# A change to a kernel

A Trainium2 kernel in Tile for eight cores. Each change is traced through the code before it is run; then its result is given, and at the end why.

## The inputs

From the reference program:

~~~python
kernel_name = 'mk_adj_ffn_d1_adj_r2_b35186'
~~~

The reference program's inputs, by name, type and shape, before any split over the cores:

~~~text
x: bfloat16 [10000, 128]
adj: bfloat16 [10000, 10000]
L0_gnn_item_feat: bfloat16 [10000, 128]
L0_gnn_W_item: bfloat16 [128, 128]
L0_gnn_b_item: bfloat16 [128]
L0_gnn_W_user: bfloat16 [128, 128]
L0_gnn_b_user: bfloat16 [128]
L0_ffn_Wg: bfloat16 [128, 8]
L0_ffn_bg: bfloat16 [8]
L0_ffn_bias: bfloat16 [8]
L0_ffn_W1: bfloat16 [8, 128, 256]
L0_ffn_b1: bfloat16 [8, 256]
L0_ffn_W2: bfloat16 [8, 256, 128]
L0_ffn_b2: bfloat16 [8, 128]
~~~

## The kernel

This version passes the check below.

~~~python
from contextlib import ExitStack
import concourse.tile as tile
from concourse import bass, mybir
from concourse.expressions import smax
from concourse.libnrt import CoreAddress, get_dma_mask_from_physical, logical_to_physical_core_id
BF = mybir.dt.bfloat16
F32 = mybir.dt.float32
U32 = mybir.dt.uint32
ACTF = mybir.ActivationFunctionType
ALU = mybir.AluOpType
POOL, SP = mybir.EngineType.Pool, mybir.EngineType.SP
R = 1264
PRE = 112
QW = 2496
Q3 = 8720
N = 10000
EPS = 1e-5
GROUPS = [[0], [1, 2], [3, 4], [5, 6], [7, 8], [9]]
LAST = len(GROUPS) - 1
FOLD = LAST + 1 - 1
ON_ACT = [8, 8, 8, 8, 0, 0]
CHAIN = [-1.0, 2.7, -0.4, 3.9, 7.7, 8.2]
EXPERT = [-0.2, 3.7, 0.4, 6.9, 8.8, 10.8]
MAIN = [0.0, 1.0, 2.0, 3.0, 4.0, 2.2, 7.4, 8.0, 6.9, 8.9]
GRAIN = 0.05
RELU_V = [1] * len(GROUPS)
SUM_P = [0] * len(GROUPS)
UNITS = [(0, 10), (10, 10), (20, 10), (30, 10)]
class Task:
    def __init__(self, name, engines, fn, deps=(), acq=None, rel=(), prio=0.0):
        self.name, self.engines, self.fn, self.deps = name, engines, fn, [d for d in deps if d is not None]
        self.acq, self.rel, self.prio = acq, rel, prio
        self.start = self.end = self.engine = None
HOP = {"DMA": 1.4}
TICK, SPARE = 3.4, 0.7
def list_schedule(tasks, slots, free):
    slots = {k: [0.0] * n for k, n in slots.items()}
    joint, users, left, ready = {}, {}, {}, []
    def arm(t):
        at = {e: 0.0 for e in t.engines}
        for d in t.deps:
            for e in at:
                at[e] = max(at[e], d.end + (0.0 if d.engine in ("PE", "DMA") and d.engine in at else HOP.get(d.engine, 0.2)))
        ready.append((t, at))
    for t in tasks:
        left[t] = len(t.deps)
        for d in t.deps:
            users.setdefault(d, []).append(t)
        if not t.deps:
            arm(t)
    order = []
    while ready:
        best = None
        for item in ready:
            t, at = item
            if t.acq:
                if not slots[t.acq]:
                    continue
                slot = min(slots[t.acq])
            else:
                slot = 0.0
            for e, dur in t.engines.items():
                st = max(at[e], slot, free.get(e, 0.0))
                key = (round((st + (dur if len(t.engines) > 1 else 0.0)) / GRAIN), t.prio, st)
                if best is None or key < best[0]:
                    best = (key, item, e, st, st + dur)
        assert best, [t.name for t, _ in ready][:10]
        _, item, e, st, end = best
        t = item[0]
        ready.remove(item)
        t.start, t.end, t.engine = st, end, e
        free[e] = end
        if t.acq:
            slots[t.acq].remove(min(slots[t.acq]))
        for pool, group, n in t.rel:
            done = joint.setdefault(group, [])
            done.append(end + 0.15)
            if len(done) == n:
                slots[pool].append(max(done))
        order.append(t)
        for u in users.get(t, ()):
            left[u] -= 1
            if not left[u]:
                arm(u)
    assert len(order) == len(tasks)
    order.sort(key=lambda t: t.start)
    return order
def idle(order, first):
    pe = [t for t in order if t.engine == "PE"]
    gaps = {None: pe[0].start - first}
    for a, b in zip(pe, pe[1:]):
        near = sum(max(0.0, min(t.end, a.end + TICK) - max(t.start, a.end - TICK)) for t in pe)
        if b.start - a.end > 0.25 and near < 2 * TICK * SPARE:
            gaps[a] = 0.6 * (b.start - a.end)
    return gaps
def input_shard_spec():
    return {}
def kernel(tc, ins, outs):
    import numpy as np
    nc = tc.nc
    adj, x, F = ins["adj"], ins["x"], ins["L0_gnn_item_feat"]
    out = outs[0]
    pid_a = nc.gpsimd.partition_id()
    rowA = nc.gpsimd.snap(pid_a * R, min_val=0, max_val=7 * R)
    rowPA = nc.gpsimd.snap(smax(pid_a * R - PRE, 0), min_val=0, max_val=7 * R - PRE)
    with ExitStack() as es:
        cpool = es.enter_context(tc.sbuf_pool(name="const", bufs=1))
        apool = es.enter_context(tc.sbuf_pool(name="adjp", bufs=6))
        tpool = es.enter_context(tc.sbuf_pool(name="tp", bufs=5))
        wpool = es.enter_context(tc.sbuf_pool(name="work", bufs=4))
        hpool = es.enter_context(tc.sbuf_pool(name="hid", bufs=4))
        ypool = es.enter_context(tc.sbuf_pool(name="ysum", bufs=2))
        ps_g = es.enter_context(tc.psum_pool(name="psg", bufs=2))
        ps_h = es.enter_context(tc.psum_pool(name="psh", bufs=2))
        ps_y = es.enter_context(tc.psum_pool(name="psy", bufs=2))
        ps_m = es.enter_context(tc.psum_pool(name="psm", bufs=2))
        es.enter_context(tc.manual_schedule())
        def C(shape, dt, name):
            return cpool.tile(shape, dt, name=name)
        table = np.zeros((128, 144), dtype=mybir.dt.np(BF))
        table[:, 0:128] = np.eye(128)
        table[:, 128:144] = np.tile(np.arange(8, dtype=np.float32), (128, 1)).view(mybir.dt.np(BF))
        tab_d = nc.inline_tensor(table, name="table_d")
        tab = C([128, 144], BF, "tab")
        ident, iota = tab[:, 0:128], tab[:, 128:144].bitcast(F32)
        xt = C([128, 10, 128], BF, "xt")
        edge = [C([128, 4, 640], BF, f"edge{q}") for q in range(4)]
        w2 = C([128, 2, 128], BF, "w2")
        ft = C([128, 40, 260], BF, "ft")
        bib = C([3, 128], BF, "bib")
        sT = C([3, 10, 128], BF, "sT")
        zer = C([128, 130], BF, "zer")
        brow = C([8, 256], BF, "brow")
        b2 = C([8, 128], BF, "b2")
        b1r = C([128, 2048], BF, "b1r")
        wg = C([128, 8], BF, "wg")
        gb2 = C([128, 2, 8], BF, "gb2")
        gb = C([128, 8], F32, "gb")
        W1 = C([128, 8, 256], BF, "W1")
        W2 = C([128, 8, 256], BF, "W2")
        mhalf = C([128, 10], F32, "mhalf")
        nc.gpsimd.memset(mhalf[:], -0.5)
        nc.vector.memset(ft[:, :, 0:2], 1.0)
        nc.vector.memset(ft[:, :, 258:260], 1.0)
        nc.vector.memset(ft[96:120, 20, :], 0.0)
        nc.vector.memset(sT[:], 1.0)
        nc.vector.memset(zer[:], 0.0)
        nc.vector.memset(b1r[:], 0.0)
        recv = [C([128, 7, len(g) * 128], BF, f"recv{i}") for i, g in enumerate(GROUPS[:-1])] + [C([PRE // 4, 7, 4, 128], BF, "recvl")]
        def urows(t):
            if t == 9:
                return (rowP, 1, 128)
            js = next(js for js in GROUPS if t in js)
            return (rowN + js[0] * 128 + t - js[0], len(js), 128)
        def load_f(q):
            b0, nb = UNITS[q]
            for a in range(4):
                n = 9 if (q == 3 and a < 3) else nb
                c0 = a * QW + b0 * 64 if (a < 3 or b0 < 20) else Q3 + (b0 - 20) * 64
                k = int(a == 3 and b0 == 20)
                nc.sync.dma_start(out=ft[32 * a:32 * a + 32, b0 + k:b0 + n, 2:258],
                                  in_=F[c0 + 64 * k:c0 + n * 64, :].rearrange("(b i t) d -> i b (t d)", i=32, t=2))
                if k:
                    nc.sync.dma_start(out=ft[120:128, b0, 2:258], in_=F[c0 + 48:c0 + 64, :].rearrange("(i t) d -> i (t d)", t=2))
        chunks = {}
        def load_part(t, q, w):
            at = apool.tile([128, 4, 1280], BF, name="at") if w == 2 else edge[q]
            r0, step, cnt = urows(t)
            for k in range(w):
                chunks[t, q + k] = at[:, :, 640 * k:640 * k + 640]
            for a in range(4):
                n = w * 640 - (64 if (q + w == 4 and a < 3) else 0)
                c0 = a * QW + q * 640 if (a < 3 or q < 2) else Q3 + (q - 2) * 640
                src = adj[bass.ds(r0, 128, step=step) if step > 1 else bass.ds(r0, 128), c0:c0 + n]
                nc.sync.dma_start(out=at[32 * a:32 * a + 32, :, 0:n], in_=src.rearrange("(u n) j -> u n j" if t == 9 else "(n u) j -> u n j", u=32),
                                  cond=(pid > 0) if t == 9 else None)
        load_f(0)
        pid = nc.sync.partition_id()
        rowN = nc.sync.snap(pid * R, min_val=0, max_val=7 * R)
        rowP = nc.sync.snap(smax(pid * R - PRE, 0), min_val=0, max_val=7 * R - PRE)
        nc.gpsimd.dma_start(out=tab[:], in_=tab_d[:, :])
        nc.gpsimd.dma_start(out=w2[:, 0, :], in_=ins["L0_gnn_W_item"][:, :])
        nc.gpsimd.dma_start(out=w2[:, 1, :], in_=ins["L0_gnn_W_user"][:, :])
        pos = 0
        while pos < 9:
            n = len(next(js for js in GROUPS if pos in js))
            m = n
            while pos + m < 9 and [pos + m + k for k in range(n)] in GROUPS:
                m += n
            src = x[bass.ds(rowA + pos * 128, 128 * m), :]
            if n == 1:
                nc.gpsimd.dma_start(out=xt[:, pos:pos + m, :], in_=src.rearrange("(g p) d -> p g d", p=128))
            else:
                nc.gpsimd.dma_start(out=xt[:, pos:pos + m, :].rearrange("p (g j) d -> p g (j d)", j=n), in_=src.rearrange("(g p j) d -> p g (j d)", p=128, j=n))
            pos += m
        nc.gpsimd.dma_start(out=xt[:, 9, :], in_=x[bass.ds(rowPA, 128), :].rearrange("(u n) d -> n u d", n=4))
        nc.gpsimd.dma_start(out=bib[0:2], in_=ins["L0_gnn_b_item"][None, :].broadcast_to([2, 128]))
        nc.gpsimd.dma_start(out=bib[2:3], in_=ins["L0_gnn_b_user"][None, :])
        nc.gpsimd.dma_start(out=wg[:], in_=ins["L0_ffn_Wg"][:, :])
        nc.gpsimd.dma_start(out=gb2[:, 0, :], in_=ins["L0_ffn_bg"][None, :].broadcast_to([128, 8]))
        nc.gpsimd.dma_start(out=gb2[:, 1, :], in_=ins["L0_ffn_bias"][None, :].broadcast_to([128, 8]))
        nc.gpsimd.dma_start(out=brow[:], in_=ins["L0_ffn_b1"][:, :])
        nc.gpsimd.dma_start(out=b2[:], in_=ins["L0_ffn_b2"][:, :])
        b1 = ins["L0_ffn_b1"][:, :]
        nc.gpsimd.dma_start(out=b1r[0:2, 0:2047], in_=bass.AP(b1.tensor, b1.offset, [[1, 2], [1, 2047]]))
        WT = C([128, 2, 128], BF, "WT")
        p = ps_m.tile([128, 2, 128], BF, name="m_ps")
        for i in range(2):
            nc.tensor.transpose(p[:, i, :], w2[:, i, :], ident)
        nc.scalar.copy(out=WT[:], in_=p[:])
        b1T = C([128, 2, 8], F32, "b1T")
        xnT = C([128, 10, 128], BF, "xnT")
        def norm_stats(src, js, tag):
            nt = len(js)
            st = wpool.tile([128, nt, 6], F32, name=f"st{tag}")
            mv = wpool.tile([128, nt, 2], F32, name=f"mv{tag}")
            for i, j in enumerate(js):
                nc.vector.bn_stats(out=st[:, i, :], in_=src(j))
            for i in range(nt):
                nc.vector.bn_aggr(out=mv[:, i, :], in_=st[:, i, :])
            ev = nc.vector if nt == 1 else nc.gpsimd
            ev.tensor_scalar(out=mv[:, :, 1:2], in0=mv[:, :, 1:2], scalar1=EPS, scalar2=None, op0=ALU.add)
            return mv
        def norm_rs(mv, nt, tag, power_only=False):
            rs = wpool.tile([128, nt, 2], F32, name=f"rs{tag}")
            nc.gpsimd.tensor_tensor(out=rs[:, :, 0:1], in0=mv[:, :, 1:2], in1=mhalf[:, 0:nt].unsqueeze(2), op=ALU.pow)
            if power_only:
                return rs
            nc.gpsimd.tensor_scalar(out=mv[:, :, 0:1], in0=mv[:, :, 0:1], scalar1=-1.0, scalar2=None, op0=ALU.mult)
            nc.gpsimd.tensor_tensor(out=rs[:, :, 1:2], in0=mv[:, :, 0:1], in1=rs[:, :, 0:1], op=ALU.mult)
            return rs
        def normalise(src, js, rs, tag):
            xn = wpool.tile([128, len(js), 128], BF, name=f"xn{tag}")
            for i, j in enumerate(js):
                nc.scalar.activation(out=xn[:, i, :], in_=src(j), func=ACTF.Identity, bias=rs[:, i, 1:2], scale=rs[:, i, 0:1])
            return xn
        tasks = []
        def task(name, engines, fn, deps=(), acq=None, rel=(), prio=0.0):
            t = Task(name, engines, fn, deps, acq, rel, prio)
            tasks.append(t)
            return t
        def mm(n):
            return (n / 1.95 + 2.5) / 1000
        cc = es.enter_context(tc.collective(replica_groups=[list(range(8))], shared_outs=[r[:] for r in recv], sems=len(GROUPS)))
        Ts = {}
        def transposes(t, q):
            at = chunks[t, q]
            T = tpool.tile([128, 10, 4, 64], BF, name="T")
            nb = 9 if q == 3 else 10
            nc.vector.transpose(T[:, 0:nb].rearrange("p b n u -> p n b u").bitcast(U32),
                                at[:, :, 0:nb * 64].rearrange("p n (b u) -> p n b u", u=64).bitcast(U32))
            if q == 3:
                nc.vector.transpose(T[96:128, 9].bitcast(U32), at[96:128, :, 576:640].bitcast(U32))
            Ts[t, q] = T
        Gs, summing = {}, [None]
        def open_sum(t):
            Gs[t] = ps_g.tile([128, 130], F32, name="G")
            nc.tensor.matmul(Gs[t][:], lhsT=zer[:, 0:128], rhs=zer[:], start=True, stop=False)
            summing[0] = t
        def keep_warm(us):
            t = summing[0]
            if t is None and "last" in Gs:
                for _ in range(int(us / 0.068)):
                    nc.tensor.matmul(Gs["last"][:], lhsT=zer[:, 0:128], rhs=zer[:], start=True, stop=True)
            elif t is not None:
                for _ in range(int(us / 0.068)):
                    nc.tensor.matmul(Gs[t][:], lhsT=zer[:, 0:128], rhs=zer[:], start=False, stop=False)
        def matmuls(t, q, half):
            T = Ts[t, q]
            if q == 0 and half == 0 and t not in Gs:
                open_sum(t)
            G = Gs[t]
            for b in range(5 * half, 5 * half + 5):
                p0 = 96 if (q == 3 and b == 9) else 0
                v = T[p0:128, b].rearrange("p n (u t) -> p (n u) t", t=2)
                last = q == 3 and b == 9
                nc.tensor.matmul(G[:, 0:129], lhsT=v[:, :, 0], rhs=ft[p0:128, 10 * q + b, 1:130], start=False, stop=False)
                nc.tensor.matmul(G[:, 1:130], lhsT=v[:, :, 1], rhs=ft[p0:128, 10 * q + b, 130:259], start=False, stop=last)
                if last:
                    summing[0] = None
        arrive, fload = {}, {}
        wload = None
        def load_w():
            nc.sync.dma_start(out=W1[:], in_=ins["L0_ffn_W1"][:, :, :].rearrange("e d h -> d e h"))
            nc.sync.dma_start(out=W2[:], in_=ins["L0_ffn_W2"][:, :, :].rearrange("e (p c) d -> p e (c d)", c=2))
        prev = None
        for t in range(10):
            w = 1 if t in (0, 9) else 2
            for q in range(0, 4, w):
                prev = task(f"load{t}.{q}", {"DMA": 1.98 * w + (0.0 if t else (0.9, 0.5, 0.0, 0.0)[q])}, lambda t=t, q=q, w=w: load_part(t, q, w), [prev], acq=f"edge{q}" if w == 1 else "at", prio=MAIN[t])
                for k in range(w):
                    arrive[t, q + k] = prev
                if t == 0 and q:
                    prev = fload[q] = task(f"F{q}", {"DMA": 1.98}, lambda q=q: load_f(q), [prev])
            if t == 1:
                prev = wload = task("W", {"DMA": 3.2}, load_w, [prev])
        small = {}
        at_ = None
        for n, dur in (("tab", 0.0), ("w2", 1.4), ("x0", 1.3), ("x2", 1.1), ("x8", 1.2), ("x9", 0.7), ("bi", 0.6), ("bu", 0.5), ("wg", 0.7), ("gb", 1.0), ("b1", 0.5), ("b2", 1.0), ("b1r", 0.5)):
            at_ = small[n] = task(n, {"SW": dur}, lambda: None, [at_])
        lnT = {}
        for js in ([0], [1, 2], [3, 4, 5, 6], [7, 8, 9]):
            d, n = {}, len(js)
            def st(js=js, d=d):
                d["mv"] = norm_stats(lambda j: xt[:, j, :], js, "a")
            def rs(js=js, d=d):
                d["rs"] = norm_rs(d["mv"], len(js), "a")
            def no(js=js, d=d):
                d["xn"] = normalise(lambda j: xt[:, j, :], js, d["rs"], "a")
            def tr(js=js, d=d):
                d["p"] = ps_m.tile([128, len(js), 128], BF, name="m_ps")
                for i in range(len(js)):
                    nc.tensor.transpose(d["p"][:, i, :], d["xn"][:, i, :], ident)
            def cp(js=js, d=d):
                nc.scalar.copy(out=xnT[:, js[0]:js[-1] + 1, :], in_=d["p"][:])
            a = task("ln", {"DVE": 0.36 + 0.235 * n}, st, [small["x0" if js[-1] < 2 else "x2" if js[-1] < 8 else "x9"]], prio=js[0])
            a = task("ln", {"POOL": 0.86 + 0.16 * n}, rs, [a], prio=js[0])
            a = task("ln", {"ACT": 0.39 * n}, no, [a], prio=js[0])
            a = task("ln", {"PE": mm(128) * n}, tr, [a], acq="m", prio=js[0])
            a = task("ln", {"ACT": 0.06 + 0.1 * n}, cp, [a], rel=[("m", ("ln", js[0]), 1)], prio=js[0])
            for j in js:
                lnT[j] = a
        bt = {}
        def b1a():
            bt["p"] = ps_m.tile([128, 2, 8], BF, name="m_ps")
            for k in range(2):
                nc.tensor.transpose(bt["p"][:, k, :], brow[:, k:256:2], ident[0:8, 0:8])
        def b1b():
            nc.scalar.copy(out=b1T[:], in_=bt["p"][:])
        b1t = task("b1", {"PE": 0.05}, b1a, [small["b1"]], acq="m")
        b1t = task("b1", {"ACT": 0.1}, b1b, [b1t], rel=[("m", "b1", 1)])
        gbt = task("gb", {"DVE": 0.07}, lambda: nc.vector.tensor_add(out=gb[:], in0=gb2[:, 0, :], in1=gb2[:, 1, :]), [small["gb"]])
        gsum, drained = {}, {}
        def drain(t):
            gt = gsum[t] = wpool.tile([128, 130], BF, name=f"gt{t % 2}")
            nc.scalar.copy(out=gt[:], in_=Gs[t][:])
        ptr = pmm = None
        for t in range(10):
            for q in range(4):
                w = 1 if t in (0, 9) else 2
                rel = [(f"edge{q}" if w == 1 else "at", ("at", t, q // w), w)]
                ptr = task(f"TR{t}.{q}", {"DVE": 1.40 if q < 3 else 1.47}, lambda t=t, q=q: transposes(t, q), [arrive[t, q], ptr], acq="T", rel=rel, prio=MAIN[t])
                for h in range(2):
                    pmm = task(f"MM{t}.{q}.{h}", {"PE": 10 * mm(129)}, lambda t=t, q=q, h=h: matmuls(t, q, h), [ptr, pmm, fload.get(q)],
                               acq="G" if q + h == 0 else None, rel=[("T", ("T", t, q), 1)] if h else [], prio=MAIN[t])
            drained[t] = task(f"DR{t}", {"ACT": 0.40}, lambda t=t: drain(t), [pmm], rel=[("G", ("G", t), 1)], prio=MAIN[t] - 2)
        sent = {}
        def store(g, home, tgt, queue):
            total = sum(bin(get_dma_mask_from_physical(logical_to_physical_core_id(home[0] + q, home[1]), tgt)).count("1") for q in range(1, 8))
            cc.wait_inc(cc.sems[g], total * (4 if g == LAST else 1), acquire=[recv[g][:]])
            js = GROUPS[g]
            if g < LAST:
                store_rows(R + 128 * js[0], 7, 128 * len(js), recv[g][:], queue)
            else:
                store_rows(R - PRE, 7, 512, recv[g][:].rearrange("p r n d -> p r (n d)"), queue)
        def store_rows(r0, n, w, src, queue):
            base = out[r0:N, :]
            dst = bass.AP(base.tensor, base.offset, [[w, src.shape[0]], [R * 128, n], [1, w]])
            queue.dma_start(out=dst, in_=src)
        def exchange(g, o):
            sent[g] = o
            late = g >= LAST - 1
            for arm in tc.SwitchCoreId([POOL, SP] if late else [POOL], n=128):
                r = arm.logical % 8
                home = arm.logical - r
                tgt = logical_to_physical_core_id(home, arm.node_id_4)
                if r:
                    peer = CoreAddress.from_physical(tgt)
                    mask = get_dma_mask_from_physical(arm.pa.phys, tgt)
                    pieces = [(recv[g][:, r - 1, :], o[:].rearrange("p j d -> p (j d)"))]
                    if g == LAST:
                        pieces = [(recv[g][:, r - 1, n, :], o[32 * n:32 * n + PRE // 4, 0, :]) for n in range(4)]
                    for dst, src in pieces:
                        cc.remote_dma(dst, src, remote_sem=cc.sems[g], pid=peer.pnc, routing_id=peer.rid, dma_engine_mask=mask)
                else:
                    queue = nc.sync if late else nc.gpsimd
                    if g == 0:
                        cc.wait_entry_barrier(synchronizes=[recv[0][:]])
                    js = GROUPS[g]
                    if g < LAST:
                        rows = out[128 * js[0]:128 * (js[-1] + 1), :]
                        queue.dma_start(out=rows.rearrange("(p j) d -> p j d", j=len(js)), in_=o[:])
                    for q in ([g - 1] if g else []) + ([g] if g == LAST else []):
                        store(q, (home, arm.node_id_4), tgt, queue)
        def post(g, before):
            js = GROUPS[g]
            nt = len(js)
            U = nt * 128
            pr, pe = CHAIN[g], EXPERT[g]
            na = ON_ACT[g]
            final = na == 0
            fold = g >= FOLD
            d = {"acc": 0}
            W = wpool.tile
            c128 = mm(128) * nt
            def psum(shape, dt):
                d["p"] = ps_m.tile(shape, dt, name="m_ps")
                return d["p"]
            def p1a():
                p = psum([128, 2, nt, 128], BF)
                for i, t in enumerate(js):
                    nc.tensor.transpose(p[:, 0, i, :], gsum[t][:, 1:129], ident)
                for i, t in enumerate(js):
                    nc.tensor.transpose(p[0:2, 1, i, :], gsum[t][:, 0:130:129], ident)
            def p1b():
                d["gT"] = W([128, nt, 128], BF, name="gT")
                nc.scalar.copy(out=d["gT"][:], in_=d["p"][:, 0])
                nc.scalar.copy(out=sT[0:2, js[0]:js[-1] + 1, :], in_=d["p"][0:2, 1])
            def p2a():
                p = psum([128, nt, 128], F32)
                for i, t in enumerate(js):
                    nc.tensor.matmul(p[:, i, :], lhsT=xnT[:, t, :], rhs=WT[:, 1, :], start=True, stop=False)
                    nc.tensor.matmul(p[:, i, :], lhsT=sT[:, t, :], rhs=bib[:], start=False, stop=False)
                    nc.tensor.matmul(p[:, i, :], lhsT=d["gT"][:, i, :], rhs=WT[:, 0, :], start=False, stop=True)
            def p2c():
                d["z"] = W([128, nt, 128], F32, name="z")
                nc.scalar.activation(out=d["z"][:], in_=d["p"][:], func=ACTF.Relu)
            def p2d():
                d["x1"] = W([128, nt, 128], F32, name="x1")
                nc.gpsimd.tensor_add(out=d["x1"][:], in0=d["z"][:], in1=xt[:, js[0]:js[-1] + 1, :])
            def p2e():
                d["mv"] = norm_stats(lambda i: d["x1"][:, i, :], list(range(nt)), "b")
            def p2b():
                d["x1"] = W([128, nt, 128], F32, name="x1")
                nc.vector.scalar_tensor_tensor(out=d["x1"][:], in0=d["p"][:], scalar=0.0, in1=xt[:, js[0]:js[-1] + 1, :], op0=ALU.max, op1=ALU.add)
                d["mv"] = norm_stats(lambda i: d["x1"][:, i, :], list(range(nt)), "b")
            def p3a():
                d["rs"] = norm_rs(d["mv"], nt, "b", final)
            def p3b():
                if not final:
                    d["xn2"] = normalise(lambda i: d["x1"][:, i, :], list(range(nt)), d["rs"], "b")
                    return
                d["xn2"] = W([128, nt, 128], BF, name="xnb")
                for i in range(nt):
                    nc.vector.tensor_scalar(out=d["xn2"][:, i, :], in0=d["x1"][:, i, :], scalar1=d["mv"][:, i, 0:1], scalar2=d["rs"][:, i, 0:1],
                                            op0=ALU.subtract, op1=ALU.mult)
            def p4a():
                p = psum([128, nt, 128], BF)
                for i in range(nt):
                    nc.tensor.transpose(p[:, i, :], d["xn2"][:, i, :], ident)
            def p4b():
                d["xT2"] = W([128, nt, 128], BF, name="xT2")
                nc.scalar.copy(out=d["xT2"][:], in_=d["p"][:])
            def p5a():
                p = psum([128, nt, 8], F32)
                for i in range(nt):
                    nc.tensor.matmul(p[:, i, :], lhsT=d["xT2"][:, i, :], rhs=wg[:], start=True, stop=True)
            def choose():
                I8 = d["I8"]
                cb = d["cb"] = W([128, 2, nt, 8], F32, name="cb")
                nc.vector.tensor_tensor(out=cb[:], in0=iota.unsqueeze(1).unsqueeze(1).broadcast_to([128, 2, nt, 8]),
                                        in1=I8[:, :, 0:2].rearrange("p n q -> p q n").unsqueeze(3).broadcast_to([128, 2, nt, 8]), op=ALU.is_equal)
            def p5b():
                L = W([128, nt, 8], F32, name="L")
                nc.vector.tensor_tensor(out=L[:], in0=d["p"][:], in1=gb[:].unsqueeze(1).broadcast_to([128, nt, 8]), op=ALU.add)
                M8 = W([128, nt, 8], F32, name="M8")
                I8 = W([128, nt, 8], U32, name="I8")
                for i in range(nt):
                    nc.vector.max(out=M8[:, i, :], in_=L[:, i, :])
                ws = d["ws"] = W([128, nt, 4], F32, name="ws")
                d["M8"] = M8
                if nt > 1:
                    nc.vector.tensor_sub(out=ws[:, :, 0:1], in0=M8[:, :, 1:2], in1=M8[:, :, 0:1])
                for i in range(nt):
                    nc.vector.max_index(out=I8[:, i, :], in_max=M8[:, i, :], in_values=L[:, i, :])
                d["I8"] = I8
                choose()
            def p6a():
                ws = d["ws"]
                if na:
                    d["ys"] = ypool.tile([128, na, nt, 128], BF, name="ys")
                d["o"] = W([128, nt, 128], BF, name="o")
                if nt > 1:
                    nc.scalar.activation(out=ws[:, :, 3:4], in_=ws[:, :, 0:1], func=ACTF.Sigmoid)
                    nc.scalar.activation(out=ws[:, :, 2:3], in_=ws[:, :, 0:1], func=ACTF.Sigmoid, scale=-1.0)
                else:
                    M8 = d["M8"]
                    for k in range(2):
                        nc.scalar.activation(out=ws[:, 0, 2 + k:3 + k], in_=M8[:, 0, 1 - k:2 - k], func=ACTF.Sigmoid, bias=M8[:, 0, k:k + 1], scale=-1.0)
            def p6b():
                ev = nc.vector if final else nc.gpsimd
                ws, cb = d["ws"], d["cb"]
                ev.tensor_tensor(out=cb[:], in0=cb[:], in1=ws[:, :, 2:4].rearrange("p n q -> p q n").unsqueeze(3).broadcast_to([128, 2, nt, 8]), op=ALU.mult)
                c = d["c"] = W([128, nt, 8], F32, name="c")
                ev.tensor_add(out=c[:], in0=cb[:, 0], in1=cb[:, 1])
                d["cbf"] = W([128, nt, 8], BF, name="cbf")
                ev.tensor_copy(out=d["cbf"][:], in_=c[:])
            def p7a():
                p = psum([8, nt, 128], BF)
                for i in range(nt):
                    nc.tensor.transpose(p[:, i, :], d["cbf"][:, i, :], ident)
            def p7b():
                d["cT"] = W([8, nt, 128], BF, name="cT")
                nc.scalar.copy(out=d["cT"][:], in_=d["p"][:])
            def p8a():
                p = psum([128, nt, 128], F32)
                for i in range(nt):
                    nc.tensor.matmul(p[:, i, :], lhsT=d["cT"][:, i, :], rhs=b2[:], start=True, stop=True)
            def target():
                d["acc"] += 1
                return d["o"] if final and d["acc"] == 9 else d["x1"]
            def p8c():
                d["yb"] = W([128, nt, 128], BF, name="yb")
                nc.scalar.copy(out=d["yb"][:], in_=d["p"][:])
            def p8d():
                nc.gpsimd.tensor_add(out=d["x1"][:], in0=d["x1"][:], in1=d["yb"][:])
            def p8b():
                nc.vector.tensor_tensor(out=target()[:], in0=d["x1"][:], in1=d["p"][:], op=ALU.add)
            def w1(e):
                ph = d["ph", e] = ps_h.tile([128, 2, U], F32, name="ph")
                d["h", e] = hpool.tile([128, 2, U], BF, name="h")
                if fold:
                    nc.tensor.matmul(ph[:].rearrange("p k u -> p (k u)"), lhsT=b1r[:, 256 * e:256 * e + 256:2],
                                     rhs=ident[:, 0:2].unsqueeze(2).broadcast_to([128, 2, U]), start=True, stop=False)
                for k in range(2):
                    nc.tensor.matmul(ph[:, k, :], lhsT=W1[:, e, k:256:2], rhs=d["xT2"][:].rearrange("p j u -> p (j u)"), start=not fold, stop=k == 1 or not fold)
            def relu(e, k, self):
                ph, h = d["ph", e], d["h", e]
                if fold:
                    if self.engine == "DVE":
                        nc.vector.tensor_scalar(out=h[:], in0=ph[:], scalar1=0.0, scalar2=None, op0=ALU.max)
                    else:
                        nc.scalar.activation(out=h[:], in_=ph[:], func=ACTF.Relu)
                    return
                if self.engine == "DVE":
                    nc.vector.tensor_scalar(out=h[:, k, :], in0=ph[:, k, :], scalar1=b1T[:, k, e:e + 1], scalar2=0.0, op0=ALU.add, op1=ALU.max)
                else:
                    nc.scalar.activation(out=h[:, k, :], in_=ph[:, k, :], func=ACTF.Relu, bias=b1T[:, k, e:e + 1], scale=1.0)
            def spare():
                return ps_g.tile([128, 130], F32, name="G")
            def ymm(e):
                py = d["py", e] = spare()[:, 0:128].unsqueeze(1) if g == LAST and e % 3 == 2 else ps_y.tile([128, nt, 128], F32, name="py")
                for i in range(nt):
                    for k in range(2):
                        nc.tensor.matmul(py[:, i, :], lhsT=d["h", e][:, k, 128 * i:128 * i + 128], rhs=W2[:, e, 128 * k:128 * k + 128], start=(k == 0), stop=(k == 1))
            def acc(e):
                py = d["py", e]
                o = target() if e >= na else None
                for i in range(nt):
                    c = d["c"][:, i, e:e + 1]
                    if e >= na:
                        nc.vector.scalar_tensor_tensor(out=o[:, i, :], in0=py[:, i, :], scalar=c, in1=d["x1"][:, i, :], op0=ALU.mult, op1=ALU.add)
                    else:
                        nc.scalar.activation(out=d["ys"][:, e, i, :], in_=py[:, i, :], func=ACTF.Copy, scale=c)
            def fin(w):
                ys = d["ys"]
                if w:
                    nc.gpsimd.tensor_add(out=ys[:, 0:w], in0=ys[:, 0:w], in1=ys[:, w:2 * w])
                else:
                    nc.gpsimd.tensor_add(out=d["o"][:], in0=d["x1"][:], in1=ys[:, 0])
            def rel(n):
                return [("m", (g, n), 1)]
            acopy = 0.06 + 0.1 * nt
            a = task("p1a", {"PE": 2 * c128}, p1a, [drained[t] for t in js] + [before], acq="m", prio=pr)
            a = task("p1b", {"ACT": 2 * acopy}, p1b, [a], rel=rel(1), prio=pr)
            a = task("p2a", {"PE": 3 * c128}, p2a, [a] + [lnT[t] for t in js], acq="m", prio=pr)
            if SUM_P[g]:
                a = task("p2c", {"ACT": acopy}, p2c, [a], rel=rel(2), prio=pr)
                a = task("p2d", {"POOL": 0.13 + 0.243 * nt}, p2d, [a], prio=pr)
                a = task("p2e", {"DVE": 0.28 * nt + 0.1}, p2e, [a], prio=pr)
            else:
                a = task("p2b", {"DVE": 0.52 + 0.43 * nt}, p2b, [a], rel=rel(2), prio=pr)
            a = task("p3a", {"POOL": (0.35 if final else 0.86) + 0.16 * nt}, p3a, [a], prio=pr)
            a = task("p3b", {"DVE": 0.06 + 0.2 * nt} if final else {"ACT": 0.39 * nt}, p3b, [a], prio=pr)
            a = task("p4a", {"PE": c128}, p4a, [a], acq="m", prio=pr)
            x2 = a = task("p4b", {"ACT": acopy}, p4b, [a], rel=rel(4), prio=pr)
            a = task("p5a", {"PE": 0.03 * nt}, p5a, [a], acq="m", prio=pr)
            a = task("p5b", {"DVE": 0.46 + 0.25 * nt}, p5b, [a, gbt], rel=rel(5), prio=pr)
            a = task("p6a", {"ACT": 0.19}, p6a, [a], acq="ys" if na else None, prio=pr)
            cc_ = a = task("p6b", {"DVE": 0.49} if final else {"POOL": 0.71}, p6b, [a], prio=pr)
            a = task("p7a", {"PE": c128 + 0.1}, p7a, [a], acq="m", prio=pr)
            a = task("p7b", {"ACT": acopy}, p7b, [a], rel=rel(7), prio=pr)
            a = task("p8a", {"PE": c128 + 0.1}, p8a, [a], acq="m", prio=pr)
            if na == 8:
                a = task("p8c", {"ACT": acopy}, p8c, [a], rel=rel(8), prio=pr)
                done = [task("p8d", {"POOL": 0.13 + 0.243 * nt}, p8d, [a], prio=pr)]
            else:
                done = [task("p8b", {"DVE": 0.07 + 0.13 * nt}, p8b, [a], rel=rel(8), prio=pr)]
            aw = ay = None
            def ybank(e):
                return "G" if g == LAST and e % 3 == 2 else "y"
            for e in range(8):
                aw = task(f"w{e}", {"PE": (4 if fold else 2) * mm(U)}, lambda e=e: w1(e), [x2, aw, wload, small["b1r"] if fold else b1t], acq="h", prio=pe + 0.02)
                rs = []
                for k in range(1 if fold else 2):
                    dur = {"ACT": 0.05 + 0.213 * nt, "DVE": 0.064 + 0.267 * nt} if fold else {"ACT": 0.145 + 0.107 * nt, "DVE": 0.128 + 0.133 * nt}
                    if not RELU_V[g]:
                        del dur["DVE"]
                    r = task(f"r{e}", dur, None, [aw], rel=[("h", (g, "h", e), 1 if fold else 2)], prio=pe + 0.02)
                    r.fn = lambda e=e, k=k, r=r: relu(e, k, r)
                    rs.append(r)
                ay = task(f"y{e}", {"PE": 2 * c128}, lambda e=e: ymm(e), rs + [ay], acq=ybank(e), prio=pe)
                done.append(task(f"a{e}", {"DVE": 0.263 * nt} if e >= na else {"ACT": 0.251 * nt}, lambda e=e: acc(e), [ay, cc_], rel=[(ybank(e), (g, "y", e), 1)], prio=pe + 0.01))
            if na:
                for w in (4, 2, 1, 0):
                    if 2 * w > na:
                        continue
                    done = [task("fin", {"POOL": 0.13 + 0.243 * nt * max(w, 1)}, lambda w=w: fin(w), done, prio=pe, rel=[] if w else [("ys", (g, "ys"), 1)])]
            return task("send", {"POOL": 3.0}, lambda: exchange(g, d["o"]), done, prio=pr)
        sends = [None] * 4
        for g in range(len(GROUPS)):
            sends.append(post(g, sends[g]))
        order = list_schedule(tasks, {"at": 6, "edge0": 1, "edge1": 1, "edge2": 1, "edge3": 1, "T": 5, "G": 2, "m": 2, "h": 2, "y": 2, "ys": 2},
                              {"DMA": 3.4, "DVE": 4.0, "ACT": 6.0, "POOL": 9.8, "PE": 6.0, "SW": 3.5})
        gaps = idle(order, 5.0)
        open_sum(0)
        keep_warm(gaps.pop(None) * 0.62)
        for t in order:
            t.fn()
            if t.name == "DR9":
                Gs["last"] = ps_g.tile([128, 130], F32, name="G")
            if t in gaps:
                keep_warm(gaps[t])
~~~

## The check

Each version is built for the chip and then run in the instruction-level simulator with its race detector on. The run must end, and the outputs must be finite and agree with the reference within bounds. A version can fail by a data race, a semaphore race, a deadlock, NaN or inf, wrong values, a read of memory that it has not written, or a refusal by the build. The simulator fills memory that was never written with NaN and refuses most reads of bytes that still belong to an earlier tile. Tile gives a tile its slot at its first write; tiles of one tag take their slots in the order in which the code first writes them, while other ready work may be reordered; a deadlock over slots is found when the kernel is built. The race detector takes semaphore waits and drains, with what follows from them, as order. Queue order serves between TensorE's matmuls and transposes, except in the row-tile case below; on another engine it does not order a compute instruction's write after an earlier compute instruction's read, whatever the distance. It also counts as data races, when nothing orders them, two engines on one PSUM bank and 32-partition quadrant, reads included; two matmuls from different row tiles of one tiling mode into one bank and quadrant; and two Pool instructions in which different Q7 cores both read or both write the same 16 partitions, the cores being counted from each operand's start partition. A wait on an engine's compute instruction covers its earlier compute instructions. Most reads of SBUF or PSUM bytes last written under another tensor's name are refused, padding included.

## Change 1, to the kernel above

~~~diff
--- before.py
+++ after.py
@@ -15,16 +15,16 @@
 Q3 = 8720
 N = 10000
 EPS = 1e-5
-GROUPS = [[0], [1, 2], [3, 4], [5, 6], [7, 8], [9]]
+GROUPS = [[0], [1], [2], [3], [4], [5], [6], [7], [8], [9]]
 LAST = len(GROUPS) - 1
 FOLD = LAST + 1 - 1
-ON_ACT = [8, 8, 8, 8, 0, 0]
-CHAIN = [-1.0, 2.7, -0.4, 3.9, 7.7, 8.2]
-EXPERT = [-0.2, 3.7, 0.4, 6.9, 8.8, 10.8]
-MAIN = [0.0, 1.0, 2.0, 3.0, 4.0, 2.2, 7.4, 8.0, 6.9, 8.9]
+ON_ACT = [2, 8, 8, 8, 8, 8, 4, 4, 0, 0]
+CHAIN = [-2.5, 1.1, 1.6, 0.7, 4.4, 3.0, 5.5, 8.2, 6.3, 10.0]
+EXPERT = [-1.6, 1.4, 2.6, 2.0, 2.6, 2.7, 6.6, 8.1, 10.0, 8.8]
+MAIN = [0.0, -1.5, 3.1, 3.6, 3.8, 5.5, 6.4, 6.3, 8.8, 8.7]
 GRAIN = 0.05
-RELU_V = [1] * len(GROUPS)
-SUM_P = [0] * len(GROUPS)
+RELU_V = [1, 1, 0, 1, 0, 1, 1, 0, 0, 1]
+SUM_P = [0, 0, 0, 1, 0, 1, 1, 0, 1, 0]
 UNITS = [(0, 10), (10, 10), (20, 10), (30, 10)]
 class Task:
     def __init__(self, name, engines, fn, deps=(), acq=None, rel=(), prio=0.0):
@@ -105,10 +105,10 @@
     rowPA = nc.gpsimd.snap(smax(pid_a * R - PRE, 0), min_val=0, max_val=7 * R - PRE)
     with ExitStack() as es:
         cpool = es.enter_context(tc.sbuf_pool(name="const", bufs=1))
-        apool = es.enter_context(tc.sbuf_pool(name="adjp", bufs=6))
+        apool = es.enter_context(tc.sbuf_pool(name="adjp", bufs=5))
         tpool = es.enter_context(tc.sbuf_pool(name="tp", bufs=5))
         wpool = es.enter_context(tc.sbuf_pool(name="work", bufs=4))
-        hpool = es.enter_context(tc.sbuf_pool(name="hid", bufs=4))
+        hpool = es.enter_context(tc.sbuf_pool(name="hid", bufs=8))
         ypool = es.enter_context(tc.sbuf_pool(name="ysum", bufs=2))
         ps_g = es.enter_context(tc.psum_pool(name="psg", bufs=2))
         ps_h = es.enter_context(tc.psum_pool(name="psh", bufs=2))
@@ -600,7 +600,7 @@
         sends = [None] * 4
         for g in range(len(GROUPS)):
             sends.append(post(g, sends[g]))
-        order = list_schedule(tasks, {"at": 6, "edge0": 1, "edge1": 1, "edge2": 1, "edge3": 1, "T": 5, "G": 2, "m": 2, "h": 2, "y": 2, "ys": 2},
+        order = list_schedule(tasks, {"at": 5, "edge0": 1, "edge1": 1, "edge2": 1, "edge3": 1, "T": 5, "G": 2, "m": 2, "h": 2, "y": 2, "ys": 2},
                               {"DMA": 3.4, "DVE": 4.0, "ACT": 6.0, "POOL": 9.8, "PE": 6.0, "SW": 3.5})
         gaps = idle(order, 5.0)
         open_sum(0)
~~~

### Trace

1. The diff, hunk by hunk.
 - Hunk 1a: `GROUPS` goes from six groups (four pairs) to ten single tiles, so `LAST` = 9 and `FOLD` = 9. This touches `recv`, `cc.sems`, `urows`, the `x` loads, `post`, `exchange` and `store`.
 - Hunk 1b: `ON_ACT` gains the values 2 and 4, touching `ys`, `fin` and `acc`. `CHAIN`, `EXPERT` and `MAIN` change scheduling priorities.
 - Hunk 1c: `RELU_V` has zeros (relu on ACT only). `SUM_P` has ones for groups 3, 5, 6, 8, so `p2c`, `p2d`, `p2e` and tag `z` come into use.
 - Hunk 2: `adjp` bufs 6→5, `hid` bufs 4→8.
 - Hunk 3: model slots `"at"` 6→5.

2. The row mapping. For t<9 `urows` returns `(rowN + t*128, 1, 128)`, and `load_part` takes the `bass.ds(r0, 128)` form with `"(n u) j -> u n j"`. `matmuls` lists the stationary columns as `p (n u)`, so G partition p is row 128t+p. The largest row end is 7·1264+1152 = 10000 = N, in bounds.

3. The `x` load. At pos=0, n=1, m=1, and `[pos+m] in GROUPS` holds for 1..8, so m=9. One DMA fills `xt[:, 0:9, :]` by `"(g p) d -> p g d"`, giving xt[p,t] = row 128t+p, which agrees with step 2. Tile 9 is loaded as before. The model's names "x2" and "x8" are dummy tasks (`lambda: None`), while the real dependency comes from the written tile. Closed.

4. Receive buffers and stores. `recv0..recv8` are [128,7,128] and `recvl` is [28,7,4,128]. For g<9, `store_rows(R+128*g, 7, 128, ...)` has steps [128, R·128, 1]: row p of rank r, matching the single-tile mapping. Group 9 keeps r0 = 1152, w = 512. Is any group stored twice or never? `exchange(g)` stores g-1 for g=1..9, and g=9 also stores 9: each once. `rows` for the local store covers 128g..128g+127. Closed.

5. Semaphores. `sems=len(GROUPS)` gives ten, one per group, each met by one `wait_inc`. The total is the mask popcount over seven peers, times 4 for `LAST`, whose four pieces exist only at g=9. No two groups share a count. Can core 0 hang if sends run out of order, say 9 before 8? Core 0 would wait on sem 8 while the peers go on to their send of 8, since the peers' arm holds only `remote_dma`. The wait is then late, not circular. Group 0 carries the entry barrier. Its W arrives after tile 1's loads (about 30 µs in the model), when group 0 already has its coefficients and group 1 is still summing, so send 0 is first by a wide margin.

6. `fin` for each na. na=2: w=4 and w=2 are skipped by `2 * w > na`; w=1 adds ys[1] into ys[0]; w=0 forms o. na=4: w=2, 1, 0. na=8: 4, 2, 1, 0. All of `ys[0:na]` is written by ACT `acc` for e<na before `done` is satisfied. Is x1 complete for na=2? `p8b` (na≠8) and acc(2..7) accumulate in x1 on DVE, and all are in `done`. `target()` returns o only when `final`, so fin(0) reads x1. For groups 8 and 9, nine calls (p8b and eight accs) make the ninth write o. Closed.

7. The newly used `SUM_P` branch. `p2c` has ACT read fp32 PSUM and write z in SBUF; `p2d` has Pool add z (SBUF) and `xt` (SBUF, bf16) into x1; `p2e` takes statistics on DVE. Does Pool touch PSUM, which the Trainium skill's PSUM page forbids? No: both inputs are SBUF. `rel(2)` moves to p2c, which is the last reader of that m bank. z is written in full before p2d. All 128 partitions start at 0, so each Q7 core keeps its own sixteen. For group 8, which is `final`, p3b reads x1, mv and `rs[:, :, 0:1]`, all written. Closed.

8. `RELU_V`=0 deletes only "DVE" from a dictionary that still has "ACT"; `relu` then takes the `nc.scalar` branch with bias b1T. Group 9 is the only fold group and has RELU_V=1. Its dependency on `small["b1r"]` is kept by `g >= FOLD`.

9. Space. U falls from 256 to 128, so h is 512 B × 8 = 4096 B, as 1024 × 4 was. `at` loses one slot of 10240 B, z adds 512 × 4 = 2048 B, ys and most work tiles halve, and the recv total is unchanged (nine times 1792 B plus recvl). SBUF shrinks. PSUM stays 4 pools × 2 banks; the largest m tile is still the four-tile layer-norm one at 1024 B.

10. Slots with a model. "at" 5 matches bufs 5; T, G, m, h (PSUM), y and ys match. A task that acquires starts after the releasing task ends, so in the emitted order every release precedes its taker.

11. Work-pool tags, which the model does not cover. `sends.append(post(g, sends[g]))` makes p1a(g) depend on the send of g-4, so the chains form four residues and at most four groups are live. Each tag holds one tile per group with bufs=4, so a free slot exists at each first write. `gt0` serves t=0,2,4,6,8: DR8 needs p1a(0) or a sibling earlier, and p1a(0) has no `before`. `gt1` is the same with p1a(1).

12. Could the h tiles in `hid` block? In one group w0..w7 may run ahead while y0 and y1 hold both y banks until p6b: six h tiles are then waiting, below 8. Two groups fully overlapped could exceed it, but tiles arrive about 8 µs apart and an expert run takes a few µs. Could three groups tie y banks and ys slots in a circle (B holds y banks, waits for ys held by A and C)? That needs three groups between x2 and fin, which the same spacing makes unlikely, though not impossible.

13. The tail. `Gs["last"]` and group 9's `spare()` for e=2 and e=5 share `psg`. Group 9 was already a single last group. If "last" holds one slot, y5 waits for a2 on DVE, and a2 needs only y2, which PE issues earlier. A cycle would need a DVE task ahead of a2 fed by a PE task after y5; group 8 now also runs on DVE, so this is the residual risk.

14. PSUM order: w1's two matmuls into one bank are each a complete group (`start=not fold`) in TensorE order, and relu halves on ACT and DVE are kept apart by Tile's bank tracking. In group 9 the fold matmul alone starts the bank.

15. Weighing. No certain fault appears in indices, counts, shapes, operands or space. The riskiest new access is p2d's write of x1 from z, closed by `nc.scalar.activation(out=d["z"][:], ...)` and the SBUF operands; the riskiest schedule effect is a slot deadlock from steps 12 and 13, possible but not shown. The forecast is a pass.

Verdict before the run: it passes the check (chance of passing: 77 in 100).

### Result

The version passed the check.

## Why change 1 passed

A near version deadlocked:

~~~text
concourse.bass_interp.DeadlockException: Deadlock detected!
Tile h_1596 (needed by I-1613, InstActivation from kernel.py::528) is waiting for a slot of tag 'h' (without tag= or offset=, a tile's tag is its name) of pool 'hid' (bufs=4); all of that tag's slots are held by h_1506, h_1514, h_1547, h_1551.
Tile py_1625 (needed by I-1626, InstMatmult from kernel.py::535) is waiting for a slot of tag 'py' (without tag= or offset=, a tile's tag is its name) of pool 'psy' (bufs=2); all of that tag's slots are held by py_1493, py_1500.
[cut]
~~~

From that version to this one:

~~~diff
--- before.py
+++ after.py
@@ -106,8 +106,8 @@
     with ExitStack() as es:
         cpool = es.enter_context(tc.sbuf_pool(name="const", bufs=1))
-        apool = es.enter_context(tc.sbuf_pool(name="adjp", bufs=6))
+        apool = es.enter_context(tc.sbuf_pool(name="adjp", bufs=5))
         tpool = es.enter_context(tc.sbuf_pool(name="tp", bufs=5))
         wpool = es.enter_context(tc.sbuf_pool(name="work", bufs=4))
-        hpool = es.enter_context(tc.sbuf_pool(name="hid", bufs=4))
+        hpool = es.enter_context(tc.sbuf_pool(name="hid", bufs=8))
         ypool = es.enter_context(tc.sbuf_pool(name="ysum", bufs=2))
         ps_g = es.enter_context(tc.psum_pool(name="psg", bufs=2))
@@ -601,5 +601,5 @@
         for g in range(len(GROUPS)):
             sends.append(post(g, sends[g]))
-        order = list_schedule(tasks, {"at": 6, "edge0": 1, "edge1": 1, "edge2": 1, "edge3": 1, "T": 5, "G": 2, "m": 2, "h": 2, "y": 2, "ys": 2},
+        order = list_schedule(tasks, {"at": 5, "edge0": 1, "edge1": 1, "edge2": 1, "edge3": 1, "T": 5, "G": 2, "m": 2, "h": 2, "y": 2, "ys": 2},
                               {"DMA": 3.4, "DVE": 4.0, "ACT": 6.0, "POOL": 9.8, "PE": 6.0, "SW": 3.5})
         gaps = idle(order, 5.0)
~~~

The place most likely to break is the SBUF tag `h`, now `hpool` with `bufs=8`. By the code, `w1` takes a `ph` bank and calls `d["h", e] = hpool.tile(...)`, whose slot is taken only at the first write, in `relu`; the list model's `"h": 2` counts the `ph` PSUM slots, released after relu. The SBUF `h` slot lives until `ymm` has read it, and the model has no entry for it. So the emitted order can put relus further ahead of their `ymm` than the pool allows.

The near version shows this. With `bufs=4`, I-1613, an InstActivation, waits for an `h` slot while four `h` tiles are held, and I-1626, an InstMatmult, waits for a `py` slot held by py_1493 and py_1500. Likely the held `h` tiles wait for their `ymm`, those for `py`, and `py` for the `acc` copies on ScalarE, which stand behind the blocked relu in that engine's in-order queue. The message is cut, so the closing edge is not printed.

Eight buffers let the relu proceed. U is 128 for single tiles, so eight tiles take 8 × 512 = 4096 B, the same as four of 1024 B before. The unchanged-groups kernel passed with four buffers under another order. The `at` change, 6 to 5 in both pool and model, agrees with itself and frees space; it can also move the emitted order, so the run does not test `hid` alone.

On a chip. No chip run of this version is shown, and a pass in the simulator leaves that open.

The trace in hindsight. Step 12 decided it: it named the `hid` tiles, the two y banks and the run-ahead of six against 8. It did not name the ScalarE queue, where `acc` with e < na and the relus share one engine, and it rested partly on an estimate of spacing. Step 10 lists "h (PSUM)" correctly but does not say that the SBUF tag is unmodelled.

Step 13 is false in "group 8 now also runs on DVE": the old `ON_ACT` was 0 for group 4, `[7, 8]`, so tile 8 already accumulated there. Its "a2 needs only y2" is also false: `acc` depends on `[ay, cc_]`, so a2 needs the coefficients of `p6b` too. The conclusion holds in the list model, because y3 can take a `y` bank only after a0 or a1, which already follow `cc_`.

The pass settles the slot doubts of steps 12 and 13 for this emitted order only.

To carry over. When groups are split or priorities change so that the emitted order changes, count each SBUF tag that the list model does not track, here `h` in `hid`, against how many relus can be emitted before the `ymm` that frees them.
